# A change to a kernel

A Trainium2 kernel in raw Bass. Each change is traced through the code before it is run; then its result is given, and at the end why.

## The inputs

From the reference program:

~~~python
kernel_name = 'mk_adj_preln_d1_adj_r2_6f2ef9'
~~~

The reference program's inputs, by name, type and shape:

~~~text
x: float32 [16, 512, 384]
adj: float32 [16, 512, 512]
L0_gnn_Wl: float32 [2, 384, 384]
L0_gnn_bl: float32 [2, 384]
L0_gnn_Ws: float32 [2, 384, 384]
L0_gnn_bs: float32 [2, 384]
L0_gnn_Wr: float32 [2, 384, 384]
L0_gnn_br: float32 [2, 384]
L0_gnn_ln_w: float32 [2, 384]
L0_gnn_ln_b: float32 [2, 384]
~~~

## The kernel

This version passes the check below.

~~~python
from contextlib import ExitStack
import concourse.bass as bass
from concourse import mybir
F32 = mybir.dt.float32
F32R = mybir.dt.float32r
ALU = mybir.AluOpType
ACT = mybir.ActivationFunctionType
P = 128
def build_digcn(nc, x, x_t, adj_t, w_t, bl, bs, br, ln_w, ln_b, ln_w0_t, ln_b0_t, out):
    n_graphs, n_rows, dim = x.shape
    layers = w_t.shape[0]
    pairs = n_graphs // 2
    assert pairs > 2
    TILES = n_rows // P
    KB = dim // P
    EXT = dim + 2
    LINE = 64
    HW_ROW = -(-EXT * 4 // LINE) * (LINE // 4)
    scale = 1.0 / float(dim) ** 0.5
    STEPS = 2 * layers
    assert (TILES, layers) == (4, 2)
    PROJ = [(t, n) for t in range(TILES) for n in range(2)]
    SELF = [(t, 2) for t in range(TILES)]
    TURN = [("T", db) for db in range(KB)]
    UNITS_0 = [("P", *p) for p in PROJ + SELF]
    UNITS_1 = [("P", *p) for p in PROJ[:4]] + [("M",)] + [("P", *p) for p in PROJ[4:] + SELF]
    ORDERS = [UNITS_0, UNITS_0 + TURN, UNITS_1 + TURN, UNITS_1]
    P_ORDER = PROJ + SELF
    ROT = 4
    ALL_UNITS = [(s, u) for s in range(STEPS) for u in ORDERS[s]]
    SCORED = [slice(0, 3), slice(1, 4), slice(2, 4), slice(0, 4, 3)]
    OFF_BLOCKS = [slice(1, 3), slice(2, 4), slice(3, 4), slice(0, 1)]
    OFF_AT = [0, 2, 4, 5]
    MIRROR_ORDER = (1, 2, 3, 0)
    MIRRORED = [[(3, 5)], [(0, 0)], [(0, 1), (1, 2)], [(1, 3), (2, 4)]]
    EIGHT = (8, 8, 8, 8)
    FOUR = (4, 4, 4, 4)
    ONE = (1, 1, 1, 1)
    N_P = (12, 12, 12, 12)
    N_E = (0, 0, 4, 4)
    N_M = (0, 0, 1, 1)
    N_Z = (4, 4, 0, 0)
    N_HT = (0, 3, 3, 0)
    N_H = (3, 3, 6, 0)
    N_OFF = (4, 4, 4, 4)
    N_SHIFT = (1, 1, 0, 0)
    N_DG = (8, 8, 8, 8)
    LEAD_T = KB
    ctx = ExitStack()
    with ctx:
        def sb(name, shape, dt=F32):
            return ctx.enter_context(nc.sbuf_tensor(name, shape, dt))
        def sem(name):
            return ctx.enter_context(nc.semaphore(name))
        w_hi = sb("w_hi", [P, layers, KB, 3 * dim], F32R)
        w_lo = sb("w_lo", [P, layers, KB, 3 * dim], F32R)
        ht_hi = sb("ht_hi", [P, 2, KB, n_rows], F32R)
        ht_lo = sb("ht_lo", [P, 2, KB, n_rows], F32R)
        et_hi = sb("et_hi", [P, TILES, n_rows], F32R)
        et_lo = sb("et_lo", [P, TILES, n_rows], F32R)
        hw_hi = sb("hw_hi", [P, TILES, 2, HW_ROW], F32R)
        hw_lo = sb("hw_lo", [P, TILES, 2, dim], F32R)
        dg = sb("dg", [P, 2, 2, 2, P], F32R)
        e_sb = sb("e_sb", [P, TILES, n_rows])
        adj_sb = [sb(f"adj_{g}", [P, TILES, n_rows]) for g in "ab"]
        x_sb = [sb(f"x_{g}", [P, TILES, dim]) for g in "ab"]
        x_norm = sb("x_norm", [P, TILES, dim])
        z = sb("z", [P, TILES, dim])
        proj = sb("proj", [P, 2, 2, dim])
        u_off = sb("u_off", [P, 6 * P])
        xt_sb = sb("xt_sb", [P, KB, n_rows])
        bias = sb("bias", [P, layers, 3, dim])
        gamma = sb("gamma", [P, dim])
        beta = sb("beta", [P, dim])
        ident = sb("ident", [P, P])
        tri = sb("tri", [P, 2, P])
        diag_junk = sb("diag_junk", [P, TILES, P])
        hs = sb("hs", [P, TILES, EXT])
        minus_half = sb("minus_half", [P, TILES])
        gamma_t = sb("gamma_t", [P, KB])
        beta_t = sb("beta_t", [P, KB])
        neg_max = sb("neg_max", [P, TILES])
        z_sum = sb("z_sum", [P, 2, TILES])
        e_diag = sb("e_diag", [P, TILES])
        den = sb("den", [P, TILES])
        den_eps = sb("den_eps", [P, TILES])
        stats = sb("stats", [P, TILES, 6])
        mv = sb("mv", [P, TILES, 2])
        var_eps = sb("var_eps", [P, TILES])
        rstd = sb("rstd", [P, TILES])
        shift = sb("shift", [P, TILES])
        x_stats = sb("x_stats", [P, TILES, 6])
        x_mv = sb("x_mv", [P, 2, 2, TILES])
        x_var_eps = sb("x_var_eps", [P, TILES])
        x_shift = sb("x_shift", [P, TILES])
        u_ps = [ctx.enter_context(nc.psum_tensor(f"u_ps{t}", [P, n_rows], F32)) for t in range(TILES)]
        rot_ps = [ctx.enter_context(nc.psum_tensor(f"rot_ps{t}", [P, n_rows], F32)) for t in range(ROT)]
        rows_dram = nc.dram_tensor("rows_dram", [2, 2 * n_rows], F32, kind="Internal").ap()
        flat_e = e_sb[:, :, :].rearrange("p t n -> p (t n)")
        diagonal_blocks = flat_e.rearrange("p (b c) -> p b c", c=P)[:, 0:TILES * TILES:TILES + 1, :]
        mean_b = x_norm[:, :, :].rearrange("p t n -> p (t n)")[:, 0:n_rows]
        rstd_b = x_norm[:, :, :].rearrange("p t n -> p (t n)")[:, n_rows:2 * n_rows]
        m_rows = u_off[:, 0:n_rows]
        ht_f32 = proj[:, :, :, :].rearrange("p a b d -> p (a b d)").rearrange("p (k n) -> p k n", n=n_rows)
        u_raw = sem("u_raw")
        u_full = sem("u_full")
        off_copied = sem("off_copied")
        max_done = sem("max_done")
        exp_done = sem("exp_done")
        masked = sem("masked")
        diag_cut = sem("diag_cut")
        diag_done = sem("diag_done")
        et_hi_done = sem("et_hi_done")
        et_lo_done = sem("et_lo_done")
        dg_done = sem("dg_done")
        p_ready = sem("p_ready")
        p_freed = sem("p_freed")
        row_sum_done = sem("row_sum_done")
        m_ready = sem("m_ready")
        m_copied = sem("m_copied")
        shifted = sem("shifted")
        t_ready = sem("t_ready")
        c_ready = sem("c_ready")
        c_freed = sem("c_freed")
        hw_hi_done = sem("hw_hi_done")
        hw_lo_done = sem("hw_lo_done")
        ht_f32_done = sem("ht_f32_done")
        ht_hi_done = sem("ht_hi_done")
        ht_lo_done = sem("ht_lo_done")
        x_stats_done = sem("x_stats_done")
        x_rstd_done = sem("x_rstd_done")
        x_shift_done = sem("x_shift_done")
        x_norm_act_done = sem("x_norm_act_done")
        x_norm_dve_done = sem("x_norm_dve_done")
        ones_done = sem("ones_done")
        stats_done = sem("stats_done")
        aggr_done = sem("aggr_done")
        den_done = sem("den_done")
        den_eps_done = sem("den_eps_done")
        var_done = sem("var_done")
        rstd_done = sem("rstd_done")
        shift_done = sem("shift_done")
        z_done = sem("z_done")
        centred = sem("centred")
        affine_done = sem("affine_done")
        final_done = sem("final_done")
        x_first = [sem(f"x_first_{t}") for t in range(TILES)]
        x_norm_loaded = sem("x_norm_loaded")
        x_rows_stored = [sem(f"x_rows_stored_{g}") for g in "ab"]
        x_rows_spread = sem("x_rows_spread")
        xt_loaded = sem("xt_loaded")
        xt_centred = sem("xt_centred")
        xt_scaled = sem("xt_scaled")
        x_loaded = [sem(f"x_loaded_{g}") for g in "ab"]
        adj_loaded = [sem(f"adj_loaded_{g}") for g in "ab"]
        bias_loaded = [sem(f"bias_loaded_{layer}") for layer in range(layers)]
        vec_loaded = sem("vec_loaded")
        col_loaded = sem("col_loaded")
        w_loaded = [sem(f"w_loaded_{c}") for c in range(layers * KB)]
        w_hi_done = sem("w_hi_done")
        w_lo0_done = sem("w_lo0_done")
        w_lo1_done = sem("w_lo1_done")
        out_stored = sem("out_stored")
        consts = sem("consts")
        zeros_done = sem("zeros_done")
        XS = 2 * TILES + 1
        X_ACT = 2
        def at(it, s, count, per):
            return it * sum(per) + (sum(per[:s]) + count)
        def place(it, s, unit):
            return it * len(ALL_UNITS) + sum(len(ORDERS[r]) for r in range(s)) + ORDERS[s].index(unit)
        def bank(it, s, *unit):
            return rot_ps[place(it, s, unit) % ROT]
        def p_count(t, n):
            return P_ORDER.index((t, n)) + 1
        def all_pairs(body):
            for it in range(pairs):
                body(it, it == 0, it == pairs - 1)
        def blocks(columns, which):
            return columns.rearrange("p (b c) -> p b c", c=P)[:, which, :]
        def rows(dram, graph):
            return dram[graph].rearrange("(t p) n -> p t n", p=P)
        def stat_rows(dram, graph):
            return dram[graph].rearrange("(p t) n -> p t n", t=TILES)
        def flat(tile, lo, hi):
            return tile[:, :, :].rearrange("p t n -> p (t n)")[:, lo:hi]
        chunks = [(layer, kb) for layer in range(layers) for kb in range(KB)]
        w_stages = [flat(e_sb, 0, 3 * dim), flat(z, 0, 3 * dim)] + [flat(x_sb[1], 0, 3 * dim)] * (1 + KB)
        block = ctx.enter_context(nc.Block())
        @block.sync
        def _(sp):
            def load_w(c):
                layer, kb = chunks[c]
                sp.dma_start(w_stages[c], w_t[layer, kb * P:(kb + 1) * P, :]).then_inc(w_loaded[c], 16)
            def load_bias(layer):
                for n, vec in enumerate((bl, br, bs)):
                    sp.dma_start(bias[:, layer, n, :],
                                 vec[layer:layer + 1, :].to_broadcast([P, dim])).then_inc(bias_loaded[layer], 16)
            def load_stat_rows(graph):
                sp.dma_start(x_norm[:, :, :], stat_rows(x, graph)).then_inc(x_norm_loaded, 16)
            def load_xt(graph):
                sp.dma_start(xt_sb[:, :, :], x_t[graph].rearrange("(k p) n -> p k n", p=P)).then_inc(xt_loaded, 16)
            def store_x_rows(graph):
                sp.wait_ge(x_rstd_done, graph + 1)
                sp.dma_start(rows_dram[graph % 2].rearrange("(q p t) -> p q t", q=2, t=TILES),
                             x_mv[:, graph % 2, :, :]).then_inc(x_rows_stored[graph % 2], 16)
            def spread_x_rows(graph):
                sp.wait_ge(x_rows_stored[graph % 2], 16 * ((graph + 1) // 2))
                sp.dma_start(flat(x_norm, 0, 2 * n_rows),
                             rows_dram[graph % 2:graph % 2 + 1, :].to_broadcast([P, 2 * n_rows])).then_inc(x_rows_spread, 16)
            for t in range(0, TILES, 2):
                sp.dma_start(x_norm[:, t, :], rows(x, 0)[:, t, :]).then_inc(x_first[t], 16)
            for c in range(KB):
                load_w(c)
            load_bias(0)
            sp.dma_start(adj_sb[0][:, :, :], rows(adj_t, 0)).then_inc(adj_loaded[0], 16)
            sp.wait_ge(t_ready, KB)
            load_stat_rows(1)
            load_xt(1)
            sp.dma_start(gamma_t[:, :], ln_w0_t[:, :]).then_inc(col_loaded, 16)
            sp.dma_start(beta_t[:, :], ln_b0_t[:, :]).then_inc(col_loaded, 16)
            store_x_rows(1)
            spread_x_rows(1)
            sp.dma_start(adj_sb[1][:, :, :], rows(adj_t, 1)).then_inc(adj_loaded[1], 16)
            load_bias(1)
            sp.dma_start(gamma[:, :], ln_w[1:2, :].to_broadcast([P, dim])).then_inc(vec_loaded, 16)
            sp.dma_start(beta[:, :], ln_b[1:2, :].to_broadcast([P, dim])).then_inc(vec_loaded, 16)
            sp.dma_start(x_sb[0][:, :, :], rows(x, 0)).then_inc(x_loaded[0], 16)
            sp.wait_ge(w_lo0_done, KB)
            load_w(KB)
            def pair(it, first, last):
                next_a, next_b = it * 2 + 2, it * 2 + 3
                if not last:
                    sp.wait_ge(xt_scaled, KB * (next_a - 1))
                    load_stat_rows(next_a)
                    sp.wait_ge(ht_lo_done, LEAD_T + at(it, 0, KB, N_H))
                    load_xt(next_a)
                if first:
                    sp.wait_ge(w_lo1_done, 1)
                    load_w(KB + 1)
                if not last:
                    sp.wait_ge(x_stats_done, next_a * XS + TILES)
                    load_stat_rows(next_b)
                    store_x_rows(next_a)
                    store_x_rows(next_b)
                    spread_x_rows(next_a)
                if first:
                    sp.wait_ge(w_lo1_done, 2)
                    load_w(KB + 2)
                    sp.wait_ge(w_lo1_done, KB)
                    sp.dma_start(x_sb[1][:, :, :], rows(x, 1)).then_inc(x_loaded[1], 16)
                if not last:
                    sp.wait_ge(xt_scaled, KB * next_a)
                    spread_x_rows(next_b)
                for g in range(2):
                    s = 2 + g
                    if not last:
                        sp.wait_ge(masked, at(it, s, TILES, FOUR))
                        sp.dma_start(adj_sb[g][:, :, :], rows(adj_t, it * 2 + (2 + g))).then_inc(adj_loaded[g], 16)
                        if g == 0:
                            sp.wait_ge(ht_lo_done, LEAD_T + at(it, s, 2 * KB, N_H))
                            load_xt(next_b)
                    for t in range(TILES):
                        sp.wait_ge(final_done, it * (2 * TILES) + (TILES * g + t + 1))
                        sp.dma_start(rows(out, it * 2 + g)[:, t, :], z[:, t, :]).then_inc(out_stored, 16)
                    if not last:
                        sp.dma_start(x_sb[g][:, :, :], rows(x, it * 2 + (2 + g))).then_inc(x_loaded[g], 16)
            all_pairs(pair)
            sp.wait_ge(out_stored, 16 * (n_graphs * TILES + 1))
        @block.tensor
        def _(pe):
            def products(dst, pairs_of_operands, first=True, last=True):
                n = len(pairs_of_operands)
                for m, (a_hi, a_lo, b_hi, b_lo) in enumerate(pairs_of_operands):
                    pe.matmul(dst, a_hi, b_hi, start=first and m == 0, stop=False)
                    pe.matmul(dst[:, 0:b_lo.shape[1]], a_hi, b_lo, start=False, stop=False)
                    done = pe.matmul(dst, a_lo, b_hi, start=False, stop=last and m == n - 1)
                return done
            pe.wait_ge(zeros_done, 1)
            for _ in range(5):
                pe.matmul(rot_ps[0][:, :], diag_junk[:, 0, :], flat(diag_junk, 0, n_rows), start=True, stop=True)
            pe.wait_ge(consts, 8)
            pe.wait_ge(x_norm_dve_done, TILES - X_ACT)
            pe.wait_ge(x_norm_act_done, X_ACT)
            for db in range(KB):
                for t in range(TILES):
                    done = pe.transpose(rot_ps[(db - KB) % ROT][:, t * P:(t + 1) * P],
                                        x_norm[:, t, db * P:(db + 1) * P], ident[:, :])
                done.then_inc(t_ready, 1)
            def step(it, s, first, last):
                final = last and s == STEPS - 1
                cur, layer = s % 2, s // 2
                a_t = [ht_hi[:, cur], ht_lo[:, cur]]
                def wait_bank(*unit):
                    k = place(it, s, unit) - ROT
                    if k < 0:
                        return
                    turn, (r, before) = k // len(ALL_UNITS), ALL_UNITS[k % len(ALL_UNITS)]
                    if before[0] == "P":
                        pe.wait_ge(p_freed, at(turn, r, p_count(*before[1:]), N_P))
                    elif before[0] == "T":
                        pe.wait_ge(ht_lo_done, LEAD_T + at(turn, r, before[1] + 1, N_H))
                    else:
                        pe.wait_ge(m_copied, at(turn, r, 1, N_M))
                def scores(t):
                    pe.wait_ge(c_freed, at(it, s, t + 1, FOUR) - TILES)
                    lo, hi = t * P, (t + 1) * P
                    which = SCORED[t]
                    products(blocks(u_ps[t][:, :], which),
                             [(a_t[0][:, kb, lo:hi], a_t[1][:, kb, lo:hi],
                               blocks(a_t[0][:, kb, :], which), blocks(a_t[1][:, kb, :], which))
                              for kb in range(KB)]).then_inc(u_raw, 1)
                def project(t, n):
                    wait_bank("P", t, n)
                    lo, hi = t * P, (t + 1) * P
                    cols = slice(n * dim, (n + 1) * dim)
                    products(bank(it, s, "P", t, n)[:, 0:dim],
                             [(a_t[0][:, kb, lo:hi], a_t[1][:, kb, lo:hi],
                               w_hi[:, layer, kb, cols], w_lo[:, layer, kb, cols])
                              for kb in range(KB)]).then_inc(p_ready, 1)
                def mirror(t):
                    pe.wait_ge(off_copied, at(it, s, (4, 2, 3, 4)[t], N_OFF))
                    for column, source in MIRRORED[t]:
                        done = pe.transpose(u_ps[t][:, column * P:(column + 1) * P],
                                            u_off[:, source * P:(source + 1) * P], ident[:, :])
                    done.then_inc(u_full, 1)
                def turn_h(db):
                    wait_bank("T", db)
                    for t in range(TILES):
                        done = pe.transpose(bank(it, s, "T", db)[:, t * P:(t + 1) * P],
                                            z[:, t, db * P:(db + 1) * P], ident[:, :])
                    done.then_inc(t_ready, 1)
                def spread_max():
                    pe.wait_ge(max_done, at(it, s, TILES, N_E))
                    wait_bank("M")
                    for t in range(TILES):
                        done = pe.transpose(bank(it, s, "M")[:, t * P:(t + 1) * P],
                                            neg_max[:, t:t + 1].to_broadcast([P, P]), ident[:, :])
                    done.then_inc(m_ready, 1)
                def attend(i):
                    dst = u_ps[i][:, 0:EXT]
                    lo, hi = i * P, (i + 1) * P
                    for m, j in enumerate(j for j in range(TILES) if j != i):
                        if i == 0:
                            pe.wait_ge(et_lo_done, at(it, s, j + 1, FOUR))
                            pe.wait_ge(hw_lo_done, at(it, s, 2 * j + 2, EIGHT))
                        n = int(j < i)
                        products(dst, [(et_hi[:, j, lo:hi], et_lo[:, j, lo:hi],
                                        hw_hi[:, j, n, 0:EXT], hw_lo[:, j, n, :])], first=m == 0, last=False)
                    pe.wait_ge(dg_done, at(it, s, 2 * (i + 1), N_DG))
                    products(dst, [(dg[:, i % 2, 0, n, :], dg[:, i % 2, 1, n, :],
                                    hw_hi[:, i, n, 0:EXT], hw_lo[:, i, n, :])
                                   for n in range(2)], first=False).then_inc(c_ready, 1)
                def first_scores():
                    for kb in range(KB):
                        pe.wait_ge(ht_lo_done, kb + 1)
                        for t in range(TILES):
                            lo, hi, which = t * P, (t + 1) * P, SCORED[t]
                            done = products(blocks(u_ps[t][:, :], which),
                                            [(a_t[0][:, kb, lo:hi], a_t[1][:, kb, lo:hi],
                                              blocks(a_t[0][:, kb, :], which), blocks(a_t[1][:, kb, :], which))],
                                            first=kb == 0, last=kb == KB - 1)
                            if kb == KB - 1:
                                done.then_inc(u_raw, 1)
                if first and s == 0:
                    first_scores()
                else:
                    pe.wait_ge(ht_lo_done, LEAD_T + (at(it, 2, KB, N_H) if s == 3 else at(it, s, 0, N_H)))
                    for t in range(TILES):
                        scores(t)
                if first and s == 0:
                    pe.wait_ge(w_lo0_done, KB)
                if first and s == 2:
                    pe.wait_ge(w_lo1_done, KB)
                project(0, 0)
                for t in MIRROR_ORDER:
                    mirror(t)
                project(0, 1)
                for what in ORDERS[s][2:]:
                    if what[0] == "P":
                        project(*what[1:])
                    elif what[0] == "M":
                        spread_max()
                    else:
                        if what[1] == 0:
                            pe.wait_ge(z_done, at(it, s, 0, N_Z))
                        turn_h(what[1])
                for i in range(TILES):
                    attend(i)
            all_pairs(lambda it, first, last: [step(it, s, first, last) for s in range(STEPS)])
        @block.scalar
        def _(act):
            def x_normalise_first():
                act.wait_ge(x_shift_done, 1)
                for t in range(X_ACT):
                    act.activation(x_norm[:, t, :], x_norm[:, t, :], ACT.Identity, bias=x_shift[:, t:t + 1],
                                   scale=x_mv[:, 0, 1, t:t + 1]).then_inc(x_norm_act_done, 1)
            def round_w(c):
                layer, kb = chunks[c]
                act.wait_ge(w_loaded[c], 16)
                act.activation(w_hi[:, layer, kb, :], w_stages[c], ACT.Copy).then_inc(w_hi_done, 1)
            for t in range(1, TILES, 2):
                act.dma_start(x_norm[:, t, :], rows(x, 0)[:, t, :]).then_inc(x_first[t], 16)
            x_normalise_first()
            round_w(0)
            for db in range(KB):
                act.wait_ge(t_ready, db + 1)
                act.activation(ht_hi[:, 0, db, :], rot_ps[(db - KB) % ROT][:, :], ACT.Relu).then_inc(ht_hi_done, 1)
            for c in range(1, KB):
                round_w(c)
            def step(it, s, first, last):
                final = last and s == STEPS - 1
                layer = s // 2
                def copy_off(t):
                    act.wait_ge(u_raw, at(it, s, t + 1, FOUR))
                    width = 2 * P if t < 2 else P
                    first_block = OFF_BLOCKS[t].start
                    act.activation(u_off[:, OFF_AT[t] * P:OFF_AT[t] * P + width],
                                   u_ps[t][:, first_block * P:first_block * P + width],
                                   ACT.Copy).then_inc(off_copied, 1)
                def exp(t):
                    if layer == 0:
                        act.wait_ge(u_full, at(it, s, MIRROR_ORDER.index(t) + 1, FOUR))
                        act.activation(u_ps[t][:, :], u_ps[t][:, :], ACT.Exp, scale=scale,
                                       accum_out=z_sum[:, s % 2, t:t + 1]).then_inc(exp_done, 1)
                    else:
                        act.wait_ge(shifted, at(it, s, t + 1, N_E))
                        act.activation(u_ps[t][:, :], u_ps[t][:, :], ACT.Exp).then_inc(exp_done, 1)
                def row_sum(t):
                    act.wait_ge(max_done, at(it, s, t + 1, N_E))
                    act.activation(e_sb[:, t, :], u_ps[t][:, :], ACT.Exp, bias=neg_max[:, t:t + 1],
                                   scale=scale, accum_out=z_sum[:, s % 2, t:t + 1]).then_inc(row_sum_done, 1)
                def copy_max():
                    act.wait_ge(m_ready, at(it, s, 1, N_M))
                    act.activation(m_rows, bank(it, s, "M")[:, :], ACT.Copy).then_inc(m_copied, 1)
                def round_proj(t):
                    for n in range(2):
                        act.wait_ge(p_freed, at(it, s, p_count(t, n), N_P))
                        act.activation(hw_hi[:, t, n, 0:dim], proj[:, t % 2, n, :], ACT.Copy).then_inc(hw_hi_done, 1)
                def round_e(i):
                    act.wait_ge(masked, at(it, s, i + 1, FOUR))
                    act.activation(et_hi[:, i, :], e_sb[:, i, :], ACT.Copy).then_inc(et_hi_done, 1)
                def normalise(before):
                    act.wait_ge(shift_done, at(it, before, 1, N_SHIFT))
                    if before == 0:
                        act.wait_ge(out_stored, it * 128 + 16)
                    for t in range(TILES):
                        act.activation(z[:, t, :], hs[:, t, 0:dim], ACT.Identity, bias=shift[:, t:t + 1],
                                       scale=rstd[:, t:t + 1]).then_inc(z_done, 1)
                def round_x(db):
                    graph = it * 2 + (1 if s == 0 else 2)
                    act.wait_ge(xt_scaled, KB * (graph - 1) + (db + 1))
                    if s == 2 and db == 0:
                        act.wait_ge(p_ready, at(it, s, 3 * TILES, N_P))
                    act.activation(ht_hi[:, graph % 2, db, :], xt_sb[:, db, :], ACT.Copy).then_inc(ht_hi_done, 1)
                def round_h(db):
                    act.wait_ge(t_ready, LEAD_T + at(it, s, db + 1, N_HT))
                    src, parity = bank(it, s, "T", db)[:, :], 1 - s % 2
                    if db == 0:
                        act.wait_ge(hw_lo_done, at(it, s, 2 * TILES, EIGHT))
                    if first and s == 1 and db == 0:
                        act.wait_ge(col_loaded, 32)
                    act.activation(ht_f32[:, db, :], src, ACT.Relu, bias=beta_t[:, db:db + 1],
                                   scale=gamma_t[:, db:db + 1]).then_inc(ht_f32_done, 1)
                    act.wait_ge(ht_f32_done, at(it, s, db + 1, N_HT))
                    act.activation(ht_hi[:, parity, db, :], ht_f32[:, db, :], ACT.Copy).then_inc(ht_hi_done, 1)
                for t in range(TILES):
                    copy_off(t)
                if s in (1, 2):
                    normalise(s - 1)
                if layer == 0:
                    exp(0)
                    exp(1)
                    round_proj(0)
                    exp(2)
                    exp(3)
                    round_e(0)
                    round_e(1)
                    round_proj(1)
                    round_e(2)
                    round_e(3)
                else:
                    for t in range(TILES):
                        row_sum(t)
                    round_proj(0)
                    copy_max()
                    exp(0)
                    exp(1)
                    round_proj(1)
                    exp(2)
                    round_e(0)
                    exp(3)
                    round_e(1)
                if first and s == 1:
                    round_w(KB + 1)
                round_proj(2)
                if layer == 1:
                    round_e(2)
                    round_e(3)
                round_proj(3)
                if s in (1, 2):
                    for db in range(KB):
                        round_h(db)
                if s == 0 or (s == 2 and not last):
                    for db in range(KB):
                        round_x(db)
                if first and s == 0:
                    round_w(KB)
                if first and s == 1:
                    round_w(KB + 2)
            all_pairs(lambda it, first, last: [step(it, s, first, last) for s in range(STEPS)])
        @block.vector
        def _(dve):
            def x_statistics(t):
                dve.bn_stats(x_stats[:, t, :], x_norm[:, t, :]).then_inc(x_stats_done, 1)
            def x_variance(graph):
                dve.wait_ge(x_stats_done, graph * XS + TILES)
                for t in range(TILES):
                    dve.bn_aggr(x_mv[:, graph % 2, :, t], x_stats[:, t, :]).then_inc(x_stats_done, 1)
                dve.wait_ge(x_stats_done, graph * XS + 2 * TILES)
                if graph > 0:
                    dve.wait_ge(x_rstd_done, graph)
                dve.tensor_scalar(x_var_eps[:, :], x_mv[:, graph % 2, 1, :], 1e-5, None,
                                  ALU.add).then_inc(x_stats_done, 1)
            def x_normalise_first():
                dve.wait_ge(x_rstd_done, 1)
                dve.scalar_tensor_tensor(out=x_shift[:, :], in0=x_mv[:, 0, 0, :], scalar=-1.0, in1=x_mv[:, 0, 1, :],
                                         op0=ALU.mult, op1=ALU.mult).then_inc(x_shift_done, 1)
                dve.wait_ge(x_shift_done, 1)
                for t in range(X_ACT, TILES):
                    dve.tensor_scalar(x_norm[:, t, :], x_norm[:, t, :], x_mv[:, 0, 1, t:t + 1], x_shift[:, t:t + 1],
                                      ALU.mult, ALU.add).then_inc(x_norm_dve_done, 1)
            dve.memset(diag_junk[:, :, :], 0.0).then_inc(zeros_done, 1)
            for t in range(TILES):
                dve.wait_ge(x_first[t], 16)
                x_statistics(t)
            x_variance(0)
            x_normalise_first()
            for db in range(KB):
                dve.wait_ge(ht_hi_done, db + 1)
                dve.scalar_tensor_tensor(out=ht_lo[:, 0, db, :], in0=rot_ps[(db - KB) % ROT][:, :], scalar=0.0,
                                         in1=ht_hi[:, 0, db, :].bitcast(F32), op0=ALU.max,
                                         op1=ALU.subtract).then_inc(ht_lo_done, 1)
            for c in range(1, KB):
                dve.wait_ge(w_hi_done, c + 1)
                dve.tensor_tensor(w_lo[:, 0, c, :], w_stages[c], w_hi[:, 0, c, :].bitcast(F32),
                                  ALU.subtract).then_inc(w_lo0_done, 1)
            dve.wait_ge(w_lo0_done, KB)
            dve.wait_ge(zeros_done, 1)
            dve.wait_ge(consts, 6)
            def step(it, s, first, last):
                final = last and s == STEPS - 1
                g, layer = s % 2, s // 2
                next_a, next_b = it * 2 + 2, it * 2 + 3
                def x_stats_of(graph, tiles):
                    if tiles[0] == 0:
                        dve.wait_ge(x_norm_loaded, 16 * graph)
                    for t in tiles:
                        x_statistics(t)
                def x_scale(graph, db):
                    dve.wait_ge(xt_centred, KB * (graph - 1) + (db + 1))
                    dve.scalar_tensor_tensor(out=xt_sb[:, db, :], in0=xt_sb[:, db, :], scalar=0.0, in1=rstd_b,
                                             op0=ALU.max, op1=ALU.mult).then_inc(xt_scaled, 1)
                def row_max(t):
                    dve.wait_ge(u_full, at(it, s, MIRROR_ORDER.index(t) + 1, FOUR))
                    dve.tensor_scalar(e_sb[:, t, :], u_ps[t][:, :], -scale, None, ALU.mult, ALU.min,
                                      accum_out=neg_max[:, t:t + 1]).then_inc(max_done, 1)
                def mask(t):
                    if t == 0:
                        dve.wait_ge(adj_loaded[g], it * 16 + 16)
                    dve.wait_ge(exp_done, at(it, s, t + 1, FOUR))
                    dve.tensor_tensor(e_sb[:, t, :], u_ps[t][:, :], adj_sb[g][:, t, :],
                                      ALU.mult).then_inc(masked, 1)
                def e_low(i):
                    dve.wait_ge(et_hi_done, at(it, s, i + 1, FOUR))
                    dve.tensor_tensor(et_lo[:, i, :], e_sb[:, i, :], et_hi[:, i, :].bitcast(F32),
                                      ALU.subtract).then_inc(et_lo_done, 1)
                def shift_scores(t):
                    if t == 0:
                        dve.wait_ge(m_copied, at(it, s, 1, N_M))
                    dve.wait_ge(row_sum_done, at(it, s, t + 1, N_E))
                    dve.scalar_tensor_tensor(out=u_ps[t][:, :], in0=u_ps[t][:, :], scalar=scale, in1=m_rows,
                                             op0=ALU.mult, op1=ALU.add).then_inc(shifted, 1)
                def diagonals():
                    dve.wait_ge(masked, at(it, s, TILES, FOUR))
                    dve.tensor_tensor(diag_junk[:, :, :], diagonal_blocks, ident[:, :].unsqueeze(1).to_broadcast([P, TILES, P]),
                                      ALU.mult).then_inc(diag_cut, 1)
                    dve.wait_ge(diag_cut, at(it, s, 1, ONE))
                    dve.tensor_reduce(e_diag[:, :], diag_junk[:, :, :], mybir.AxisListType.X, ALU.add).then_inc(diag_done, 1)
                def evacuate(t, n):
                    if first and s in (0, 2) and (t, n) == (0, 0):
                        dve.wait_ge(bias_loaded[layer], 48)
                    dve.wait_ge(p_ready, at(it, s, p_count(t, n), N_P))
                    if n == 2:
                        if t == 0 and s in (1, 2):
                            dve.wait_ge(z_done, at(it, s, 0, N_Z))
                        dst = hs[:, t, 0:dim]
                    else:
                        if t >= 2:
                            dve.wait_ge(hw_lo_done, at(it, s, 2 * t + (n - 3), EIGHT))
                        dst = proj[:, t % 2, n, :]
                    dve.tensor_tensor(dst, bank(it, s, "P", t, n)[:, 0:dim], bias[:, layer, n, :],
                                      ALU.add).then_inc(p_freed, 1)
                def h_low(db):
                    dve.wait_ge(ht_hi_done, LEAD_T + at(it, s, db + 1, N_H))
                    parity = 1 - s % 2
                    dve.tensor_tensor(ht_lo[:, parity, db, :], ht_f32[:, db, :],
                                      ht_hi[:, parity, db, :].bitcast(F32), ALU.subtract).then_inc(ht_lo_done, 1)
                def x_low(graph, db):
                    dve.wait_ge(ht_hi_done, LEAD_T + at(it, s, (KB if s == 2 else 0) + db + 1, N_H))
                    dve.tensor_tensor(ht_lo[:, graph % 2, db, :], xt_sb[:, db, :],
                                      ht_hi[:, graph % 2, db, :].bitcast(F32), ALU.subtract).then_inc(ht_lo_done, 1)
                def denominator(cols, nth):
                    dve.scalar_tensor_tensor(out=den[:, cols], in0=z_sum[:, s % 2, cols], scalar=1e-10,
                                             in1=hs[:, cols, dim], op0=ALU.mult, op1=ALU.add).then_inc(den_done, 1)
                    dve.wait_ge(den_done, at(it, s, nth, ONE))
                    dve.scalar_tensor_tensor(out=den_eps[:, cols], in0=den[:, cols], scalar=1e-12,
                                             in1=den[:, cols], op0=ALU.mult, op1=ALU.mult).then_inc(den_eps_done, 1)
                def variance(cols, nth, aggregated):
                    dve.wait_ge(den_eps_done, at(it, s, nth, ONE))
                    dve.wait_ge(aggr_done, at(it, s, aggregated, FOUR))
                    dve.tensor_tensor(var_eps[:, cols], mv[:, cols, 1], den_eps[:, cols], ALU.add).then_inc(var_done, 1)
                def centre(i):
                    if i == 0 and s == 3:
                        dve.wait_ge(out_stored, it * 128 + 16 * (1 + TILES))
                    if i == 0 and first and s == 2:
                        dve.wait_ge(vec_loaded, 32)
                    dve.scalar_tensor_tensor(out=z[:, i, :], in0=hs[:, i, 0:dim], scalar=mv[:, i, 0:1],
                                             in1=gamma[:, :], op0=ALU.subtract,
                                             op1=ALU.mult).then_inc(centred, 1)
                def affine(t):
                    dve.wait_ge(centred, at(it, s, t + 1, N_E))
                    dve.scalar_tensor_tensor(out=z[:, t, :], in0=z[:, t, :], scalar=rstd[:, t:t + 1],
                                             in1=beta[:, :], op0=ALU.mult,
                                             op1=ALU.add).then_inc(affine_done, 1)
                def add_x(t):
                    if t == 0:
                        dve.wait_ge(x_loaded[g], it * 16 + 16)
                    dve.wait_ge(affine_done, at(it, s, t + 1, N_E))
                    dve.scalar_tensor_tensor(out=z[:, t, :], in0=z[:, t, :], scalar=0.0,
                                             in1=x_sb[g][:, t, :], op0=ALU.max,
                                             op1=ALU.add).then_inc(final_done, 1)
                def finish(i):
                    if i == 0:
                        dve.wait_ge(diag_done, at(it, s, 1, ONE))
                        dve.wait_ge(p_freed, at(it, s, 3 * TILES, N_P))
                        dve.wait_ge(ones_done, at(it, s, 1, ONE))
                    else:
                        dve.wait_ge(stats_done, at(it, s, i, FOUR))
                    dve.wait_ge(c_ready, at(it, s, i + 1, FOUR))
                    dve.scalar_tensor_tensor(out=hs[:, i, 0:dim + 1], in0=hs[:, i, 0:dim + 1],
                                             scalar=e_diag[:, i:i + 1], in1=u_ps[i][:, 0:dim + 1], op0=ALU.mult,
                                             op1=ALU.add).then_inc(c_freed, 1)
                    if i > 0 and not final:
                        aggregate(i - 1)
                    dve.wait_ge(c_freed, at(it, s, i + 1, FOUR))
                    dve.bn_stats(stats[:, i, :], hs[:, i, 0:dim]).then_inc(stats_done, 1)
                def aggregate(i):
                    dve.bn_aggr(mv[:, i, :], stats[:, i, :]).then_inc(aggr_done, 1)
                if first and s == 0:
                    x_stats_of(1, range(TILES))
                    x_variance(1)
                if s == 1 and not last:
                    x_stats_of(next_a, range(TILES))
                    x_variance(next_a)
                if s == 2 and not last:
                    for db in range(KB):
                        x_scale(next_a, db)
                if layer == 0:
                    evacuate(0, 0)
                    mask(0)
                    evacuate(0, 1)
                    mask(1)
                    mask(2)
                    evacuate(1, 0)
                    mask(3)
                    e_low(0)
                    evacuate(1, 1)
                    e_low(1)
                    evacuate(2, 0)
                    e_low(2)
                    evacuate(2, 1)
                    e_low(3)
                    if s == 1 and not last:
                        x_stats_of(next_b, range(0, 2))
                    evacuate(3, 0)
                    if s == 1 and not last:
                        x_stats_of(next_b, range(2, TILES))
                    evacuate(3, 1)
                    if s == 1 and not last:
                        x_variance(next_b)
                    diagonals()
                    for t in range(TILES):
                        evacuate(t, 2)
                else:
                    evacuate(0, 0)
                    for t in range(TILES):
                        row_max(t)
                    evacuate(0, 1)
                    evacuate(1, 0)
                    evacuate(1, 1)
                    shift_scores(0)
                    shift_scores(1)
                    evacuate(2, 0)
                    shift_scores(2)
                    shift_scores(3)
                    mask(0)
                    evacuate(2, 1)
                    mask(1)
                    mask(2)
                    evacuate(3, 0)
                    mask(3)
                    e_low(0)
                    evacuate(3, 1)
                    e_low(1)
                    evacuate(0, 2)
                    e_low(2)
                    e_low(3)
                    for t in range(1, TILES):
                        evacuate(t, 2)
                    diagonals()
                if s in (1, 2):
                    for db in range(KB):
                        h_low(db)
                if s == 0:
                    for db in range(KB):
                        x_scale(next_a - 1, db)
                if final:
                    for i in range(TILES):
                        finish(i)
                        dve.wait_ge(stats_done, at(it, s, i + 1, FOUR))
                        aggregate(i)
                        if i > 0:
                            dve.wait_ge(rstd_done, at(it, s, i, ONE))
                            affine(i - 1)
                            add_x(i - 1)
                        dve.wait_ge(aggr_done, at(it, s, i + 1, FOUR))
                        centre(i)
                    dve.wait_ge(rstd_done, at(it, s, TILES, ONE))
                    affine(TILES - 1)
                    add_x(TILES - 1)
                    return
                for i in range(TILES):
                    finish(i)
                    if layer == 1 and 0 < i < TILES - 1:
                        dve.wait_ge(aggr_done, at(it, s, i, FOUR))
                        centre(i - 1)
                    if s == 0 and i < 2:
                        for db in ((0,), (1, 2))[i]:
                            x_low(next_a - 1, db)
                    if s == 2 and not last and i in (1, 2):
                        for db in ((0, 1), (2,))[i - 1]:
                            x_low(next_a, db)
                dve.wait_ge(stats_done, at(it, s, TILES, FOUR))
                denominator(slice(0, TILES), 1)
                aggregate(TILES - 1)
                variance(slice(0, TILES), 1, TILES)
                if layer == 0:
                    dve.wait_ge(rstd_done, at(it, s, 1, ONE))
                    dve.scalar_tensor_tensor(out=shift[:, :], in0=mv[:, :, 0], scalar=-1.0, in1=rstd[:, :],
                                             op0=ALU.mult, op1=ALU.mult).then_inc(shift_done, 1)
                    return
                centre(TILES - 2)
                centre(TILES - 1)
                dve.wait_ge(rstd_done, at(it, s, 1, ONE))
                for t in range(TILES):
                    affine(t)
                    if t > 0:
                        add_x(t - 1)
                add_x(TILES - 1)
            all_pairs(lambda it, first, last: [step(it, s, first, last) for s in range(STEPS)])
        @block.gpsimd
        def _(pool):
            pool.memset(ident[:, :], 0.0).then_inc(consts, 1)
            pool.memset(tri[:, :, :], 1.0).then_inc(consts, 1)
            pool.memset(minus_half[:, :], -0.5).then_inc(consts, 1)
            pool.wait_ge(consts, 3)
            pool.affine_select(out=ident[:, :], in_=ident[:, :], compare_op=ALU.not_equal, fill=1.0,
                               base=0, pattern=[[-1, P]], channel_multiplier=1).then_inc(consts, 1)
            pool.affine_select(out=tri[:, 0, :], in_=tri[:, 0, :], compare_op=ALU.is_gt, fill=0.0,
                               base=0, pattern=[[-1, P]], channel_multiplier=1).then_inc(consts, 1)
            pool.affine_select(out=tri[:, 1, :], in_=tri[:, 1, :], compare_op=ALU.is_gt, fill=0.0,
                               base=0, pattern=[[1, P]], channel_multiplier=-1).then_inc(consts, 1)
            pool.memset(rstd[:, :], 0.0).then_inc(out_stored, 16)
            def x_rstd_of(graph):
                pool.wait_ge(x_stats_done, (graph + 1) * XS)
                pool.tensor_tensor(x_mv[:, graph % 2, 1, :], x_var_eps[:, :], minus_half[:, :],
                                   ALU.pow).then_inc(x_rstd_done, 1)
            def x_centre(graph):
                pool.wait_ge(xt_loaded, 16 * graph)
                pool.wait_ge(x_rows_spread, 16 * graph)
                for db in range(KB):
                    pool.tensor_tensor(xt_sb[:, db, :], xt_sb[:, db, :], mean_b, ALU.subtract).then_inc(xt_centred, 1)
            pool.memset(hw_hi[:, :, :, dim:dim + 1].bitcast(F32), 1.0).then_inc(consts, 1)
            pool.memset(hw_hi[:, :, :, dim + 1:EXT].bitcast(F32), 0.0).then_inc(consts, 1)
            x_rstd_of(0)
            pool.wait_ge(w_hi_done, 1)
            pool.tensor_tensor(w_lo[:, 0, 0, :], w_stages[0], w_hi[:, 0, 0, :].bitcast(F32),
                               ALU.subtract).then_inc(w_lo0_done, 1)
            def split_w(c):
                pool.wait_ge(w_hi_done, c + 1)
                pool.tensor_tensor(w_lo[:, 1, c - KB, :], w_stages[c], w_hi[:, 1, c - KB, :].bitcast(F32),
                                   ALU.subtract).then_inc(w_lo1_done, 1)
            def step(it, s, first, last):
                final = last and s == STEPS - 1
                def set_ones():
                    pool.memset(hs[:, :, dim:EXT], 1.0).then_inc(ones_done, 1)
                def proj_low(t):
                    for n in range(2):
                        pool.wait_ge(hw_hi_done, at(it, s, 2 * t + (n + 1), EIGHT))
                        pool.tensor_tensor(hw_lo[:, t, n, :], proj[:, t % 2, n, :],
                                           hw_hi[:, t, n, 0:dim].bitcast(F32), ALU.subtract).then_inc(hw_lo_done, 1)
                def triangles(i):
                    if i >= 2:
                        pool.wait_ge(c_ready, at(it, s, i - 1, FOUR))
                    for part, src in enumerate((et_hi, et_lo)):
                        if part == 0:
                            pool.wait_ge(et_hi_done, at(it, s, i + 1, FOUR))
                        else:
                            pool.wait_ge(et_lo_done, at(it, s, i + 1, FOUR))
                        block_t = src[:, i, i * P:(i + 1) * P].bitcast(F32)
                        pool.tensor_tensor(dg[:, i % 2, part, :, :], block_t.unsqueeze(1).to_broadcast([P, 2, P]),
                                           tri[:, :, :], ALU.mult).then_inc(dg_done, 1)
                def rstd_of(cols, nth):
                    pool.wait_ge(var_done, at(it, s, nth, ONE))
                    pool.tensor_tensor(rstd[:, cols], var_eps[:, cols], minus_half[:, cols],
                                       ALU.pow).then_inc(rstd_done, 1)
                if not (first and s == 0):
                    pool.wait_ge(den_done, at(it, s, 0, ONE))
                if first and s == 0:
                    x_rstd_of(1)
                if s == 1 and not last:
                    x_rstd_of(it * 2 + 2)
                proj_low(0)
                set_ones()
                proj_low(1)
                if s < 2:
                    triangles(0)
                    proj_low(2)
                    triangles(1)
                    proj_low(3)
                    if s == 1 and not last:
                        x_rstd_of(it * 2 + 3)
                    if first and s == 0:
                        x_centre(1)
                else:
                    proj_low(2)
                    proj_low(3)
                    triangles(0)
                    triangles(1)
                if first and s == 1:
                    split_w(KB + 1)
                def close_tile(i):
                    cols = slice(i, i + 1)
                    pool.wait_ge(c_freed, at(it, s, i + 1, FOUR))
                    pool.tensor_scalar(den[:, cols], z_sum[:, s % 2, cols], 1e-10, hs[:, i, dim:dim + 1],
                                       ALU.mult, ALU.add).then_inc(den_done, 1)
                    pool.wait_ge(den_done, at(it, s, i + 1, ONE))
                    pool.tensor_scalar(den_eps[:, cols], den[:, cols], 1e-12, den[:, cols],
                                       ALU.mult, ALU.mult).then_inc(den_eps_done, 1)
                    pool.wait_ge(den_eps_done, at(it, s, i + 1, ONE))
                    pool.wait_ge(aggr_done, at(it, s, i + 1, FOUR))
                    pool.tensor_tensor(var_eps[:, cols], mv[:, cols, 1], den_eps[:, cols], ALU.add).then_inc(var_done, 1)
                    rstd_of(cols, i + 1)
                if final:
                    triangles(2)
                    close_tile(0)
                    triangles(3)
                    for i in range(1, TILES):
                        close_tile(i)
                    return
                triangles(2)
                triangles(3)
                if first and s == 0:
                    split_w(KB)
                if first and s == 1:
                    split_w(KB + 2)
                if s in (1, 3) and not last:
                    x_centre(it * 2 + (2 if s == 1 else 3))
                rstd_of(slice(0, TILES), 1)
            all_pairs(lambda it, first, last: [step(it, s, first, last) for s in range(STEPS)])
def kernel(x, adj, L0_gnn_Wl, L0_gnn_bl, L0_gnn_Ws, L0_gnn_bs, L0_gnn_Wr, L0_gnn_br, L0_gnn_ln_w, L0_gnn_ln_b):
    import numpy as np
    import concourse.bacc as bacc
    from concourse.bass_utils import run_bass_kernel_spmd
    nc = bacc.Bacc("TRN2", target_bir_lowering=False, num_devices=1)
    data = {
        "x": x, "x_t": np.transpose(x, (0, 2, 1)), "adj_t": np.transpose(adj, (0, 2, 1)),
        "w_t": np.transpose(np.concatenate((L0_gnn_Wl, L0_gnn_Wr, L0_gnn_Ws), axis=1), (0, 2, 1)),
        "bl": L0_gnn_bl, "bs": L0_gnn_bs, "br": L0_gnn_br,
        "ln_w": L0_gnn_ln_w, "ln_b": L0_gnn_ln_b,
        "ln_w0_t": np.transpose(np.reshape(L0_gnn_ln_w[0], (-1, P))),
        "ln_b0_t": np.transpose(np.reshape(L0_gnn_ln_b[0], (-1, P))),
    }
    arrays, args = {}, {}
    for name, value in data.items():
        a = np.ascontiguousarray(value)
        arrays[f"{name}_dram"] = a
        args[name] = nc.dram_tensor(f"{name}_dram", a.shape, mybir.dt.from_np(a.dtype), kind="ExternalInput").ap()
    args["out"] = nc.dram_tensor("out_dram", x.shape, F32, kind="ExternalOutput").ap()
    build_digcn(nc, **args)
    result = run_bass_kernel_spmd(nc, [arrays], core_ids=[0])
    return result.results[0]["out_dram"]
~~~

## The check

Each version is built for the chip and then run in the instruction-level simulator with its race detector on. The run must end, and the outputs must be finite and agree with the reference within bounds. A version can fail by a data race, a semaphore race, a deadlock, NaN or inf, wrong values, a read of memory that it has not written, or a refusal by the build. The simulator fills memory that was never written with NaN and refuses most reads of bytes that still belong to an earlier tile.

## Change 1, to the kernel above

~~~diff
--- before.py
+++ after.py
@@ -585,6 +585,7 @@
                     dve.wait_ge(masked, at(it, s, TILES, FOUR))
                     dve.tensor_tensor(diag_junk[:, :, :], diagonal_blocks, ident[:, :].unsqueeze(1).to_broadcast([P, TILES, P]),
                                       ALU.mult).then_inc(diag_cut, 1)
+                    dve.transpose(diag_junk[:, 0, 0:32], diag_junk[:, 1, 0:32])
                     dve.wait_ge(diag_cut, at(it, s, 1, ONE))
                     dve.tensor_reduce(e_diag[:, :], diag_junk[:, :, :], mybir.AxisListType.X, ALU.add).then_inc(diag_done, 1)
                 def evacuate(t, n):
~~~

### Trace

1. One hunk, inside `diagonals()` on the vector queue. It adds `dve.transpose(diag_junk[:, 0, 0:32], diag_junk[:, 1, 0:32])` between the `tensor_tensor` that writes `diag_junk` (increment of `diag_cut`) and `dve.wait_ge(diag_cut, at(it, s, 1, ONE))`. It reads block 1, columns 0..31, and writes block 0, columns 0..31, on 128 partitions, F32 in SBUF. No semaphore is attached, and no new buffer is made.

2. Is the operand legal? Output and input are both [128, 32] F32 in SBUF, starting at partition 0. The Trainium skill's VectorE page says that the engine's transpose works in 32x32 blocks and goes to SBUF. With 128 partitions and 32 columns there are four blocks, one per quadrant, each transposed in place. Both dims divide by 32 and the shapes are equal. Whether a 4-byte element is allowed in this transpose the Trainium skill does not say; its 2-byte rule is for the DMA path. A refusal stays possible but nothing printed points to it.

3. Who writes the bytes read? `diag_junk[:, 1, 0:32]` is written by the `tensor_tensor` directly in front, on the same queue: `diag_junk[:, :, :]` = `diagonal_blocks` times `ident`. The completion of that write is signalled by `diag_cut`. For it=0, s=0 `at(0, 0, 1, ONE)` is 1; at s=3 it is 4; for it=1, s=0 it is 5. The wait for that count stands after the new line, so the transpose is issued with no wait on its producer. The preceding wait, `dve.wait_ge(masked, at(it, s, TILES, FOUR))`, covers the writes of `e_sb`, not the `tensor_tensor` behind it.

4. Does queue order close it? The Trainium skill's VectorE page states that the flush between operations does not make a same-engine read-after-write safe without a semaphore, and gives measured stale reads. The kernel itself puts a wait between every such pair: `diag_cut` before `tensor_reduce`, `c_freed` before `bn_stats`, `den_done` before `den_eps`. So the transpose's read of block 1 races the `tensor_tensor` write of block 1, and its write of block 0 races that write of block 0. No intervening vector instruction stands between them.

5. What follows the transpose? The wait on `diag_cut` is met by the `tensor_tensor`'s increment; the transpose posts none. `tensor_reduce(e_diag[:, :], diag_junk[:, :, :], ...)` then reads block 0 columns 0..31 with nothing ordering it after the transpose. That is a second unordered pair on the same bytes, on every step.

6. Would the values survive if order held? Block 1 after the cut is diagonal: entry (p, c) is nonzero only for p = c. Columns 0..31 hold nonzeros only on partitions 0..31, itself a diagonal 32x32 block, whose transpose is itself; the other three blocks are zero and stay zero. Block 0 columns 0..31 thus receive tile 1's diagonal for partitions 0..31, and tile 0's is overwritten. `e_diag[p, 0]` for p in 0..31 becomes tile 1's value e(128+p, 128+p) in place of e(p, p).

7. Does that matter to the output? `finish(0)` multiplies `hs[:, 0, 0:dim+1]` by `e_diag[:, 0:1]`, and both numerator and denominator column take that factor. Where the two masked diagonals differ, `finish(0)` changes up to 32 rows of tile 0 in each step. Wrong values are thus a fault as well, unless the drawn adjacency makes the diagonals agree, which the printed lines do not show.

8. Deadlock or semaphore race? The counts are untouched: `diag_cut` still rises by one per step and no wait changes. The other user of `diag_junk`, the tensor engine's five warm-up matmuls, reads it before the main steps; `masked` reaches the vector engine only after those matmuls, through `u_raw` and the exponentials. No cycle appears.

9. Weighing. The unordered write and read in step 4 is present at the first `diagonals()` of it=0, s=0 on every schedule, and the detector meets it there, ahead of the comparison of outputs in step 7. A build refusal of the F32 transpose is the smaller alternative. The forecast is a data race on `diag_junk`.

Verdict before the run: it fails with a data race (chance of passing: 2 in 100).

### Result

The version failed with a data race.

~~~text
RaceCondition: Single-core race (core 0)
READ(diag_junk) without proper synchronization with prior op WRITE(diag_junk) which is DVE instruction #44, but this READ is only synchronized with DVE instructions through #36.
Prior Instruction I-10405 : DVE TensorTensor wait:S[masked]>=4 out=[dt.float32@diag_junk_set:[[512, 128], [1, 512]]] in=[dt.float32@e_sb_set:[[2048, 128], [640, 4], [1, 128]], dt.float32@ident_set:[[128, 128], [0, 4], [1, 128]]] op=AluOpType.mult  update:S[diag_cut]++1
Current Instruction I-10406 : DVE StreamTranspose out=[dt.float32@diag_junk_set:[[512, 128], [1, 32]]] in=[dt.float32@diag_junk_set+128:[[512, 128], [1, 32]]] 
~~~

## Trying a fix

Step 4 found this fault: prior I-10405 is the `TensorTensor`, DVE instruction #44; current I-10406 is the `StreamTranspose`, synchronized only through #36. The repair tried here waits on `diag_cut`, and also meets steps 5 to 7 by placing the transpose after the reduction, ordered by `diag_done`.

~~~diff
--- before.py
+++ after.py
@@ -586,7 +586,8 @@
                     dve.tensor_tensor(diag_junk[:, :, :], diagonal_blocks, ident[:, :].unsqueeze(1).to_broadcast([P, TILES, P]),
                                       ALU.mult).then_inc(diag_cut, 1)
-                    dve.transpose(diag_junk[:, 0, 0:32], diag_junk[:, 1, 0:32])
                     dve.wait_ge(diag_cut, at(it, s, 1, ONE))
                     dve.tensor_reduce(e_diag[:, :], diag_junk[:, :, :], mybir.AxisListType.X, ALU.add).then_inc(diag_done, 1)
+                    dve.wait_ge(diag_done, 2 * at(it, s, 1, ONE) - 1)
+                    dve.transpose(diag_junk[:, 0, 0:32], diag_junk[:, 1, 0:32]).then_inc(diag_done, 1)
                 def evacuate(t, n):
                     if first and s in (0, 2) and (t, n) == (0, 0):
@@ -644,5 +645,5 @@
                 def finish(i):
                     if i == 0:
-                        dve.wait_ge(diag_done, at(it, s, 1, ONE))
+                        dve.wait_ge(diag_done, 2 * at(it, s, 1, ONE))
                         dve.wait_ge(p_freed, at(it, s, 3 * TILES, N_P))
                         dve.wait_ge(ones_done, at(it, s, 1, ONE))
~~~

The `diag_cut` wait orders the transpose's read, and `e_diag` is complete before block 0 is overwritten, so values stay right. `diag_done` rises by two per step: the waits ask for 1 then 2 in the first step, 7 then 8 in the fourth. The wait in `finish(0)` also orders the next step's write of `diag_junk`. The remaining risk is the simulator's handling of the F32 transpose, which seems small since the build accepted it. Chance of passing: 93 in 100.

The patched version passed the check.

The run confirms that the patched order passes; it was not run on a chip. The patch cures the fault: the transpose now reads after `diag_cut` and writes after the reduction. It gives up the transpose's place before the reduction, so what the transpose writes into block 0 no longer reaches `e_diag`, and no printed line reads it before the next step's `tensor_tensor` overwrites it. The reduction still reads block 1 itself, for `e_diag[:, 1]`. The extra `diag_done` wait and the doubled count in `finish` were not tested alone.

## Why change 1 failed

The deciding rule is that of the Trainium skill's VectorE page: the flush between vector instructions does not make a same-engine read-after-write safe. Before the change the `diag_cut` wait stood directly between the `tensor_tensor` and the `tensor_reduce` and protected both.

A chip may be harmed. The stale reads documented for this engine are of a `[P, 1]` statistic and of the tail of a write, and block 1 is not the tail of this one; if both reads are ordered, tile 1's diagonal replaces tile 0's on 32 partitions (not run).

The trace in hindsight. The forecast was right, and step 4 decided it.

The runs settle step 2's doubt: the build accepted the FP32 transpose, and the patched version passed with it in place. The second unordered pair of step 5, and the overwritten diagonal of steps 6 and 7, were not reached in the failing run. The patched version has neither, because `e_diag` is complete before the transpose writes block 0, and the transpose now has its own increment.

To carry over. When an instruction is inserted between a vector write and the wait on that write's semaphore, check whether it touches the written bytes: queue order on that engine does not order the read, and the later wait does not cover the inserted instruction's own output.
